# Three-layer compressed interaction network forward pass with a linear output

A Trainium2 kernel in raw Bass, and a series of changes to it. Each change is traced through the code, then its result is given.

The batch is cut into 16 chunks of 512 columns, and iteration i runs layer 1 on chunk i, layer 2 on chunk i - 1 and layer 3 on chunk i - 2, as nine groups in all. DVE multiplies field rows into a ring of three `z` slots, and PE accumulates each layer in its own `y_ps` bank (layer 3's last chunk uses layer 2's); ACT applies bias and ReLU, and DVE sums over the embedding dimension. A split group has most tiles rounded by ACT into `zh`, with the remainder formed by GpSimd or DVE in `zl`, so that PE adds three products per tile; nine of the first ten groups are native and use the fp32 tiles directly. SP issues every load and spreads the output rows of layers 1 and 2 for the next layer, except for part of chunk 0's, which ACT copies directly. Semaphores carry all order between engines, and their wait values come from helpers such as `groups_before`, `dve_tiles_before` and `splits_before`.

## The inputs

The reference program's inputs, by name, type and shape:

~~~text
r_sparse_embed: float32 [512, 32, 16]
L0_rec_W1: float32 [128, 1024]
L0_rec_b1: float32 [128]
L0_rec_W2: float32 [128, 2048]
L0_rec_b2: float32 [128]
L0_rec_W3: float32 [128, 2048]
L0_rec_b3: float32 [128]
L0_rec_Wo: float32 [1, 256]
L0_rec_bo: float32 [1]
~~~

## The kernel

This version passes the check below.

~~~python
from contextlib import ExitStack
import concourse.bass as bass
from concourse import mybir
F32 = mybir.dt.float32
F32R = mybir.dt.float32r
ALU = mybir.AluOpType
ACT = mybir.ActivationFunctionType
AX_X = mybir.AxisListType.X
P = 128
Q = 32
D = 16
BATCH = 512
N = BATCH * D
CH = 512
NCHUNK = N // CH
SAMPLES = CH // D
EARLY = BATCH - SAMPLES
HALF = 64
X_HALF = {1: slice(0, HALF), 2: slice(HALF, P)}
RESULTS = {1: slice(HALF, P), 2: slice(0, HALF), 3: slice(0, P)}
GT = 4
RING = 3
SPLIT = {1: (2,), 2: (3, 3, 3, 3), 3: (3, 3, 3, 3)}
BY_DVE = {1: (1,), 2: (1, 0, 1, 0), 3: (1, 0, 1, 0)}
ZX_BANK = {0: 1, 1: 0, 3: 1, 5: 0, 7: 1}
X_TILE = {1: 2, 2: 3, 3: 3}
POOL_TILE = {1: 3, 2: 1, 3: 1}
QUARTER = {1: 1, 2: 0, 3: 0}
ROWS = 2 * Q
PARTS = 3
ZT = 4
GROUPS = {layer: len(s) for layer, s in SPLIT.items()}
PER_ITER = sum(GROUPS.values())
DVE_PER_ITER = sum(n for by_dve in BY_DVE.values() for n in by_dve)
FIRST = {1: 0, 2: GROUPS[1], 3: GROUPS[1] + GROUPS[2]}
NATIVE = (0, 1, 2, 3, 4, 6, 7, 8, 9)
NATIVE_CUT = 2
BSLOTS = 3
XSLOTS = 2
NAT1 = GT - SPLIT[1][0]
XT = GT + 2
XQ = GT
XREP = GT + 1
LOOP = (4, NCHUNK - 2)
LAYERS = {1: (2, 1, 3), 2: (3, 1, 2)}
DIRECT = {2: (1, 1), 3: (1, 0)}
HALVED = 3
def tile_places(layer):
    native = [(g, t) for g, s in enumerate(SPLIT[layer]) for t in range(GT - s)]
    split = [(g, t) for g, s in enumerate(SPLIT[layer]) for t in range(GT - s, GT)]
    return native, split
def split_part(layer, part):
    if layer == 1:
        return slice(0, sum(SPLIT[1]))
    middle = sum(SPLIT[layer][:GROUPS[layer] // 2])
    return (slice(0, middle), slice(middle, sum(SPLIT[layer])))[part]
def layers_of(i):
    return [layer for layer in in_order(i) if exists(i - layer + 1)]
def in_order(i):
    return LAYERS.get(i, (1, 2, 3)) if isinstance(i, int) else (1, 2, 3)
def positions(i):
    return [FIRST[layer] + g for layer in in_order(i) for g in range(GROUPS[layer])]
def groups_before(i):
    if isinstance(i, int) and (i < 2 or i > NCHUNK):
        return sum(GROUPS[layer] for k in range(i) for layer in layers_of(k))
    return i * PER_ITER + (sum(GROUPS[layer] for k in range(2) for layer in layers_of(k)) - 2 * PER_ITER)
def dve_tiles_before(i):
    if isinstance(i, int) and (i < 3 or i > NCHUNK):
        return sum(by_dve for k in range(i) for *_, by_dve in dve_tiles(k))
    return i * DVE_PER_ITER + (sum(by_dve for k in range(3) for *_, by_dve in dve_tiles(k)) - 3 * DVE_PER_ITER)
def dve_tiles(i):
    order = [(layer, g) for layer in layers_of(i) for g in range(GROUPS[layer])]
    return [(layer, g, 0 if is_native(groups_before(i) + k) else BY_DVE[layer][g])
            for k, (layer, g) in enumerate(order)]
def groups_through(layer, c):
    i = c + layer - 1
    if isinstance(i, int):
        here = layers_of(i)
        return groups_before(i) + sum(GROUPS[k] for k in here[:here.index(layer) + 1])
    return groups_before(i) + FIRST[layer] + GROUPS[layer]
def is_native(q):
    return isinstance(q, int) and q in NATIVE
def splits_before(q):
    return q - natives_before(q)
def natives_before(q):
    return sum(n < q for n in NATIVE) if isinstance(q, int) else len(NATIVE)
def i_is(i, number):
    return isinstance(i, int) and i == number
def exists(chunk):
    return not isinstance(chunk, int) or 0 <= chunk < NCHUNK
def steps(i):
    found, q, e = [], groups_before(i), dve_tiles_before(i)
    for layer, g, by_dve in dve_tiles(i):
        found.append((FIRST[layer] + g, layer, g, q + len(found), e))
        e = e + by_dve
    return found
def parts_of(layer, g):
    by_dve = BY_DVE[layer][g]
    return GT - SPLIT[layer][g], GT + QUARTER[layer] - by_dve, by_dve
def slot_of(i, k):
    return (groups_before(i) + k) % RING if isinstance(i, int) else k % RING
assert groups_before(2) % RING == 0 and PER_ITER % RING == 0
def iterate(engine, body, last):
    for i in range(LOOP[0]):
        body(i)
    with engine.Fori(LOOP[0], LOOP[1]) as i:
        body(i)
    for i in range(LOOP[1], last + 1):
        body(i)
def cin_kernel(nc, xt, pick, w1, w2, w3, cols, bo, out):
    with ExitStack() as ctx:
        def sb(name, shape, dt=F32):
            return ctx.enter_context(nc.sbuf_tensor(name, shape, dt))
        def sem(name):
            return ctx.enter_context(nc.semaphore(name))
        nat = {layer: len(tile_places(layer)[0]) for layer in (1, 2, 3)}
        spl = {layer: len(tile_places(layer)[1]) for layer in (1, 2, 3)}
        w1_sb = sb("w1_sb", [P, 2 * GT + 2, P])
        w_raw = {1: sb("w1_sum", [P, GT * GROUPS[1], P]), 2: sb("w2_raw", [P, GT * GROUPS[2], P]),
                 3: sb("w3_raw", [P, GT * GROUPS[3], P])}
        wh = {layer: sb(f"w{layer}_high", [P, spl[layer], P], F32R) for layer in (1, 2, 3)}
        wl = {layer: sb(f"w{layer}_low", [P, spl[layer], P], F32R) for layer in (1, 2, 3)}
        wq_raw = w1_sb[:, 2 * GT:, :]
        wq = sb("wq", [P, 2, P], F32R)
        cols_sb = sb("cols_sb", [P, 5])
        bo_sb = sb("bo_sb", [1, 1])
        shifted = sb("shifted", [P, XSLOTS * XT * CH])
        b_fac = sb("b_fac", [P, BSLOTS * 8 * CH])
        z = sb("z", [P, RING, ZT, CH])
        zh = sb("zh", [P, RING, PARTS, CH], F32R)
        zl = sb("zl", [P, RING, PARTS, CH], F32R)
        x_out = {layer: sb(f"x{layer}_sb", [P, CH]) for layer in (1, 2)}
        results12 = sb("results12", [P, CH])
        results3 = sb("results3", [P, CH])
        a_rep = {2: sb("a2_rep", [P, 2, CH]), 3: sb("a3_rep", [P, 2, CH])}
        z_fifth = results3
        pick_sb = w_raw[3][0:Q, 0:2 * GT, :]
        pooled12 = sb("pooled12", [P, BATCH + SAMPLES])
        pooled3 = sb("pooled3", [P, BATCH])
        terms = sb("terms", [P, EARLY])
        ones = sb("ones", [P, 1])
        out_sb = sb("out_sb", [1, BATCH])
        def psum(name, shape):
            return ctx.enter_context(nc.psum_tensor(name, shape, F32))
        x_ps = psum("x_ps", [P, CH])
        a_ps = psum("a_ps", [P, 2, CH])
        zx_ps = psum("zx_ps", [P, 2, CH])
        y_ps = {layer: psum(f"y{layer}_ps", [P, CH]) for layer in (1, 2, 3)}
        w1_loaded = sem("w1_loaded")
        w1_rest_loaded = sem("w1_rest_loaded")
        w_loaded = {2: (sem("w2_loaded"), sem("w2_rest_loaded")),
                    3: (sem("w3_loaded"), sem("w3_rest_loaded"))}
        cols_loaded = sem("cols_loaded")
        bo_loaded = sem("bo_loaded")
        w1_summed = sem("w1_summed")
        w1_rest_summed = sem("w1_rest_summed")
        w_rounded = {layer: sem(f"w{layer}_rounded") for layer in (1, 2, 3)}
        w_split = {layer: sem(f"w{layer}_split") for layer in (1, 2, 3)}
        wq_rounded = sem("wq_rounded")
        wq_made = sem("wq_made")
        x0_loaded = sem("x0_loaded")
        x_loaded = sem("x_loaded")
        fields_loaded = sem("fields_loaded")
        pick_loaded = sem("pick_loaded")
        b0_picked = sem("b0_picked")
        b0_made = sem("b0_made")
        b_half_loaded = {c: (sem(f"b{c}_loaded"), sem(f"b{c}_rest_loaded")) for c in range(1, HALVED)}
        b_loaded = sem("b_loaded")
        x_in_psum = sem("x_in_psum")
        a_spread = {2: (sem("a2_0_spread"), sem("a2_1_spread")),
                    3: (sem("a3_0_spread"), sem("a3_1_spread"))}
        a_in_psum = {2: (sem("a2_0_in_psum"), sem("a2_1_in_psum")),
                     3: (sem("a3_0_in_psum"), sem("a3_1_in_psum"))}
        z_native_ready = sem("z_native_ready")
        z_ready = sem("z_ready")
        zh_ready = sem("zh_ready")
        zl_ready = sem("zl_ready")
        zx_ready = sem("zx_ready")
        zxh_ready = sem("zxh_ready")
        zxl_ready = sem("zxl_ready")
        pick_banks = (zx_ps[:, 0, :], zx_ps[:, 1, :], x_ps[:], y_ps[3][:])
        z_fifth_ready = sem("z_fifth_ready")
        group_used = sem("group_used")
        x_ready = {layer: sem(f"x{layer}_ready") for layer in (1, 2)}
        results_ready = {layer: sem(f"results{layer}_ready") for layer in (1, 2, 3)}
        pooled12_done = sem("pooled12_done")
        pooled3_done = sem("pooled3_done")
        zeros_set = sem("zeros_set")
        ones_set = sem("ones_set")
        terms_made = sem("terms_made")
        last_begun = sem("last_begun")
        out_summed = sem("out_summed")
        out_ready = sem("out_ready")
        out_stored = sem("out_stored")
        LAST = (NCHUNK - 1) * ROWS * CH
        X_DMAS, B_DMAS, A_DMAS = 8, 4, (2, 3)
        def bank(layer, c):
            return y_ps[2] if layer == 3 and i_is(c, NCHUNK - 1) else y_ps[layer]
        block = ctx.enter_context(nc.Block())
        @block.sync
        def _(sp):
            def rows_of(c, first, partitions, tiles):
                run = bass.AP(xt.tensor, first * CH, partitions + tiles[:-1] + [[1, LAST + tiles[-1][1]]])
                n = bass.ds(c * (ROWS * CH), tiles[-1][1])
                return run[:, n] if len(tiles) == 1 else run[:, :, n]
            def load_x(c):
                if not isinstance(c, int) or c > 1:
                    sp.wait_ge(x_loaded, (c - 1) * (16 * X_DMAS))
                place = (c % XSLOTS) * (XT * CH)
                loaded = x0_loaded if i_is(c, 0) else x_loaded
                for r in range(P // Q):
                    sp.dma_start(shifted[Q * r:Q * r + Q, bass.ds(place, GT * CH)],
                                 rows_of(c, GT * r, [[CH, Q]], [[1, GT * CH]])).then_inc(loaded, 16)
                    if r > 0 or not i_is(c, 0):
                        load_ends(c, r, place, loaded)
            def load_ends(c, r, place, loaded):
                ends = shifted[Q * r:Q * r + Q, bass.ds(place + XQ * CH, 2 * CH)].rearrange("p (t n) -> p t n", t=2)
                sp.dma_start(ends, rows_of(c, Q // 2, [[CH, Q]], [[Q // 2 * CH, 2], [1, CH]])).then_inc(loaded, 16)
            def load_b(c, parts=None):
                if not isinstance(c, int) or c > HALVED:
                    sp.wait_ge(b_loaded, (c - HALVED) * (16 * B_DMAS))
                if not isinstance(c, int) or c >= BSLOTS:
                    sp.wait_ge(z_native_ready, groups_before(c))
                for j, end, loaded in parts or ((0, 8, b_loaded),):
                    size = (end - j) * CH
                    dst = b_fac[:, bass.ds((c % BSLOTS) * (8 * CH) + j * CH, size)]
                    for m in range(4):
                        sp.dma_start(dst[Q * m:Q * m + Q], rows_of(c, 8 * m + j, [[0, Q]], [[1, size]])
                                     ).then_inc(loaded, 16)
            def spread(layer, c, halves=(0, 1)):
                sp.wait_ge(x_ready[layer], c + 1)
                top = X_HALF[layer].start
                for k, to, rows, count in ((0, 0, 0, 2), (0, 2, 0, 2), (1, 1, 0, 2), (1, 3, 0, 1), (1, 0, 1, 1)):
                    if k in halves:
                        sp.dma_start(a_rep[layer + 1][Q * to:Q * (to + count), k, :],
                                     x_out[layer][top + Q * rows:top + Q * (rows + count), :]
                                     ).then_inc(a_spread[layer + 1][k], 16)
            def load_w(layer, w, part):
                middle = nat[layer] + split_part(layer, 0).stop
                tiles = slice(0, middle) if part == 0 else slice(middle, GT * GROUPS[layer])
                sp.dma_start(w_raw[layer][:, tiles, :], w[:, tiles, :]).then_inc(w_loaded[layer][part], 16)
            def load_b_half(c, j):
                load_b(c, ((4 * j, 4 * j + 4, b_half_loaded[c][j]),))
            load_ends(0, 0, 0, fields_loaded)
            sp.dma_start(pick_sb, pick).then_inc(pick_loaded, 16)
            load_x(0)
            sp.dma_start(w1_sb[:, 0:2 * NAT1], w1[:, 0:2 * NAT1]).then_inc(w1_loaded, 16)
            sp.dma_start(w1_sb[:, 2 * NAT1:], w1[:, 2 * NAT1:]).then_inc(w1_rest_loaded, 16)
            sp.dma_start(cols_sb[:], cols).then_inc(cols_loaded, 16)
            load_w(2, w2, 0)
            load_w(2, w2, 1)
            load_x(1)
            sp.wait_ge(b0_picked, 2 * GT)
            load_w(3, w3, 0)
            load_w(3, w3, 1)
            sp.wait_ge(x_ready[1], 1)
            load_x(2)
            load_b_half(1, 0)
            load_b_half(1, 1)
            spread(2, 0, (1,))
            load_b_half(2, 0)
            spread(1, 1)
            load_b_half(2, 1)
            load_x(3)
            sp.dma_start(bo_sb[:], bo).then_inc(bo_loaded, 16)
            def body(i):
                if i_is(i, 0) or i_is(i, 1):
                    return
                if exists(i):
                    spread(1, i)
                if exists(i + 2):
                    load_x(i + 2)
                if exists(i - 1):
                    spread(2, i - 1)
                if exists(i + 1):
                    load_b(i + 1)
            iterate(sp, body, NCHUNK)
            sp.wait_ge(out_ready, 2)
            sp.dma_start(out.rearrange("b o -> o b"), out_sb[:]).then_inc(out_stored, 16)
            sp.wait_ge(out_stored, 16)
        @block.scalar
        def _(act):
            def x_to_psum(c):
                act.wait_ge(x_loaded, c * (16 * X_DMAS))
                nc.scalar.activation(x_ps[:], shifted[:, bass.ds((c % XSLOTS) * (XT * CH) + XREP * CH, CH)], ACT.Copy
                                     ).then_inc(x_in_psum, 1)
            def a_to_psum(layer, half, c):
                if isinstance(c, int) and c < DIRECT[layer][half]:
                    act.wait_ge(x_ready[layer - 1], c + 1)
                    top = X_HALF[layer - 1].start
                    size = (HALF, Q)[half]
                    for to, row in (((0, 0), (HALF, 0)), ((Q, 0), (2 * Q, Q), (3 * Q, 0), (0, Q)))[half]:
                        copy = nc.scalar.activation(a_ps[to:to + size, half, :],
                                                    x_out[layer - 1][top + row:top + row + size, :], ACT.Copy)
                    copy.then_inc(a_in_psum[layer][half], 1)
                    return
                act.wait_ge(a_spread[layer][half], (c + 1 - DIRECT[layer][half]) * (16 * A_DMAS[half]))
                nc.scalar.activation(a_ps[:, half, :], a_rep[layer][:, half, :], ACT.Copy
                                     ).then_inc(a_in_psum[layer][half], 1)
            def x_to_sbuf(layer, c):
                act.wait_ge(group_used, groups_through(layer, c))
                if i_is(c, 0) and layer == 1:
                    act.wait_ge(cols_loaded, 16)
                x = X_HALF[layer]
                for half in range(2):
                    if isinstance(c, int) and 0 < c <= DIRECT[layer + 1][half]:
                        act.wait_ge(a_in_psum[layer + 1][half], c)
                nc.scalar.activation(x_out[layer][x, :], bank(layer, c)[x, :], ACT.Relu,
                                     bias=cols_sb[x, layer - 1:layer]).then_inc(x_ready[layer], 1)
            def results_to_sbuf(layer, c):
                results, rows = (results12, results12, results3)[layer - 1], RESULTS[layer]
                if layer == 2:
                    act.wait_ge(pooled12_done, c + 1)
                elif not isinstance(c, int) or c > 0:
                    act.wait_ge(pooled12_done if layer == 1 else pooled3_done, c)
                nc.scalar.activation(results[rows, :], bank(layer, c)[rows, :], ACT.Relu,
                                     bias=cols_sb[rows, layer - 1:layer]).then_inc(results_ready[layer], 1)
            def y_to_sbuf(layer, c):
                if layer < 3:
                    x_to_sbuf(layer, c)
                else:
                    act.wait_ge(group_used, groups_through(layer, c))
                results_to_sbuf(layer, c)
            def b_from_psum(half):
                for j in range(GT * half, GT * half + GT):
                    act.wait_ge(b0_picked, j + 1)
                    nc.scalar.activation(b_fac[:, j * CH:(j + 1) * CH], pick_banks[j % GT], ACT.Copy
                                         ).then_inc(b0_made, 1)
            def round_w(layer, part):
                if layer > 1:
                    act.wait_ge(w_loaded[layer][part], 16)
                tiles = split_part(layer, part)
                nc.scalar.activation(wh[layer][:, tiles, :], w_raw[layer][:, nat[layer]:, :][:, tiles, :], ACT.Copy
                                     ).then_inc(w_rounded[layer], 1)
            b_from_psum(0)
            act.wait_ge(w1_rest_summed, 1)
            nc.scalar.activation(wq[:], wq_raw, ACT.Copy).then_inc(wq_rounded, 1)
            round_w(1, 0)
            round_w(2, 0)
            round_w(2, 1)
            def body(i):
                here = {step[0]: (step, k) for k, step in enumerate(steps(i))}
                for pos in positions(i):
                    if pos in here and not is_native(here[pos][0][3]):
                        (pos, layer, g, q, e), k = here[pos]
                        slot, (native, end, by_dve) = slot_of(i, k), parts_of(layer, g)
                        act.wait_ge(z_ready, q + 1)
                        nc.scalar.activation(zh[:, slot, 0:end - native, :], z[:, slot, native:end, :], ACT.Copy
                                             ).then_inc(zh_ready, 1)
                        if by_dve:
                            act.wait_ge(zx_ready, e + 1)
                            nc.scalar.activation(zh[:, slot, end - native, :], zx_ps[:, ZX_BANK[pos], :], ACT.Copy
                                                 ).then_inc(zxh_ready, 1)
                    if i_is(i, 0):
                        if pos == 0:
                            x_to_sbuf(1, 0)
                            a_to_psum(2, 0, 0)
                            b_from_psum(1)
                            a_to_psum(2, 1, 0)
                            results_to_sbuf(1, 0)
                        continue
                    if i_is(i, 1):
                        if pos == 3:
                            round_w(3, 0)
                        if pos == 4:
                            act.wait_ge(b0_made, 2 * GT)
                            x_to_psum(1)
                            round_w(3, 1)
                        if pos == 0:
                            x_to_sbuf(2, 0)
                            a_to_psum(3, 0, 0)
                        continue
                    if i_is(i, 2):
                        if pos == 6:
                            a_to_psum(3, 1, 0)
                            results_to_sbuf(2, 0)
                            y_to_sbuf(1, 1)
                        if pos == 7:
                            act.wait_ge(z_ready, groups_before(2) + 2)
                            a_to_psum(2, 0, 1)
                            x_to_psum(2)
                        if pos == 0:
                            a_to_psum(2, 1, 1)
                        if pos == 2:
                            y_to_sbuf(1, 2)
                        if pos == 4:
                            a_to_psum(2, 0, 2)
                            x_to_psum(3)
                        continue
                    if pos == 0 and i_is(i, NCHUNK):
                        act.wait_ge(z_native_ready, groups_before(i))
                    if pos == 0 and exists(i - 1):
                        a_to_psum(2, 1, i - 1)
                    if pos == 1 and i_is(i, 3):
                        y_to_sbuf(2, 1)
                    if pos == 3 and exists(i - 2):
                        a_to_psum(3, 0, i - 2)
                    if pos == 5 and exists(i - 2):
                        a_to_psum(3, 1, i - 2)
                    if pos == (6 if i_is(i, NCHUNK + 1) else 3) and exists(i - 3):
                        y_to_sbuf(3, i - 3)
                    if pos == 4 and exists(i):
                        y_to_sbuf(1, i)
                    if pos == 5 and exists(i + 1):
                        x_to_psum(i + 1)
                    if pos == 7 and exists(i):
                        a_to_psum(2, 0, i)
                    if pos == (6 if i_is(i, NCHUNK) else 7) and exists(i - 1):
                        y_to_sbuf(2, i - 1)
            iterate(act, body, NCHUNK + 2)
        @block.gpsimd
        def _(pool):
            nc.gpsimd.memset(ones[:], 1.0).then_inc(ones_set, 1)
            nc.gpsimd.memset(pooled3[:], 0.0).then_inc(zeros_set, 1)
            pool.wait_ge(w1_rest_loaded, 16)
            nc.gpsimd.tensor_tensor(w_raw[1][:, NAT1:, :], w1_sb[:, 2 * NAT1:GT + NAT1, :],
                                    w1_sb[:, GT + NAT1:2 * GT, :], ALU.add).then_inc(w1_rest_summed, 1)
            def split_w(layer, part):
                pool.wait_ge(w_rounded[layer], part + 1)
                tiles = split_part(layer, part)
                nc.gpsimd.tensor_tensor(wl[layer][:, tiles, :], w_raw[layer][:, nat[layer]:, :][:, tiles, :],
                                        wh[layer][:, tiles, :].bitcast(F32), ALU.subtract).then_inc(w_split[layer], 1)
            split_w(2, 0)
            split_w(2, 1)
            def body(i):
                for k, (pos, layer, g, q, e) in enumerate(steps(i)):
                    if i_is(i, 1) and pos == 4:
                        split_w(3, 0)
                        split_w(3, 1)
                    if is_native(q):
                        continue
                    slot, (native, end, by_dve) = slot_of(i, k), parts_of(layer, g)
                    pool.wait_ge(zh_ready, splits_before(q) + 1)
                    nc.gpsimd.tensor_tensor(zl[:, slot, 0:end - native, :], z[:, slot, native:end, :],
                                            zh[:, slot, 0:end - native, :].bitcast(F32), ALU.subtract
                                            ).then_inc(zl_ready, 1)
            iterate(pool, body, NCHUNK + 1)
        @block.vector
        def _(dve):
            def pool_dims(results, pooled, rows, block):
                return nc.vector.tensor_reduce(pooled[rows, bass.ds(block * SAMPLES, SAMPLES)],
                                               results[rows, :].rearrange("p (b d) -> p b d", d=D),
                                               AX_X, ALU.add)
            def pool12(i):
                if exists(i):
                    dve.wait_ge(results_ready[1], i + 1)
                if exists(i - 1):
                    dve.wait_ge(results_ready[2], i)
                rows = RESULTS[1] if i_is(i, 0) else RESULTS[2] if i_is(i, NCHUNK) else slice(0, P)
                pool_dims(results12, pooled12, rows, i).then_inc(pooled12_done, 1)
            def early_samples():
                dve.wait_ge(cols_loaded, 16)
                dve.wait_ge(pooled3_done, NCHUNK - 1)
                nc.vector.tensor_scalar(terms[:], pooled3[:, 0:EARLY], cols_sb[:, 4:5], None, ALU.mult
                                        ).then_inc(terms_made, 1)
                dve.wait_ge(pooled12_done, NCHUNK + 1)
                dve.wait_ge(terms_made, 1)
                for rows, first in ((RESULTS[1], 0), (RESULTS[2], SAMPLES)):
                    nc.vector.scalar_tensor_tensor(terms[rows, :], pooled12[rows, first:first + EARLY],
                                                   cols_sb[rows, 3:4], terms[rows, :], ALU.mult, ALU.add
                                                   ).then_inc(terms_made, 1)
            def pool3(c):
                dve.wait_ge(results_ready[3], c + 1)
                pool_dims(results3, pooled3, RESULTS[3], c).then_inc(pooled3_done, 1)
            def multiply(dst, factor, others):
                return nc.vector.tensor_tensor(dst, factor.unsqueeze(1).to_broadcast(list(dst.shape)), others,
                                               ALU.mult)
            def product(i, step, k):
                pos, layer, g, q, e = step
                c, slot, (native, end, by_dve) = i - (layer - 1), slot_of(i, k), parts_of(layer, g)
                if layer == 1:
                    others = shifted[:, bass.ds((c % XSLOTS) * (XT * CH), XT * CH)
                                     ].rearrange("p (t n) -> p t n", t=XT)
                    if is_native(q):
                        factor = others[:, XREP, :]
                        dve.wait_ge(fields_loaded, 16)
                        dve.wait_ge(x0_loaded, 16 * (X_DMAS - 1))
                    else:
                        factor = x_ps[:]
                        dve.wait_ge(x_in_psum, c)
                        dve.wait_ge(x_loaded, c * (16 * X_DMAS))
                else:
                    half, j = divmod(g, GROUPS[layer] // 2)
                    others = b_fac[:, bass.ds((c % BSLOTS) * (8 * CH) + GT * j * CH, GT * CH)
                                   ].rearrange("p (j n) -> p j n", j=GT)
                    if layer == 2 and i_is(c, 0):
                        dve.wait_ge(b0_made, GT * (j + 1))
                    elif layer == 2 and isinstance(c, int) and c < HALVED:
                        dve.wait_ge(b_half_loaded[c][j], 16 * B_DMAS)
                    elif layer == 2 and g == 0:
                        dve.wait_ge(b_loaded, (c - HALVED + 1) * (16 * B_DMAS))
                    factor = a_ps[:, half, :]
                    dve.wait_ge(a_in_psum[layer][half], c + 1)
                if not isinstance(q, int) or q >= RING:
                    dve.wait_ge(group_used, q - (RING - 1))
                if is_native(q):
                    multiply(z[:, slot, 0:NATIVE_CUT, :], factor, others[:, 0:NATIVE_CUT, :]
                             ).then_inc(z_native_ready, 1)
                    if i_is(i, 0):
                        dve.wait_ge(w1_loaded, 16)
                        nc.vector.tensor_tensor(w_raw[1][:, 0:NAT1, :], w1_sb[:, 0:NAT1, :],
                                                w1_sb[:, NAT1:2 * NAT1, :], ALU.add).then_inc(w1_summed, 1)
                    multiply(z[:, slot, NATIVE_CUT:, :], factor, others[:, NATIVE_CUT:GT, :]).then_inc(z_ready, 1)
                    if layer == 1:
                        multiply(z_fifth[:].unsqueeze(1), factor, others[:, XQ:XQ + 1, :]).then_inc(z_fifth_ready, 1)
                    return
                pool = POOL_TILE[layer] if by_dve else native
                multiply(z[:, slot, native:end, :], factor, others[:, pool:pool + end - native, :]).then_inc(z_ready, 1)
                if by_dve:
                    done = e - 1 if pos == 1 else e
                    if not isinstance(e, int) or done > 0:
                        dve.wait_ge(zxl_ready, done)
                    bank = ZX_BANK[pos]
                    multiply(zx_ps[:, bank:bank + 1, :], factor, others[:, X_TILE[layer]:X_TILE[layer] + 1, :]
                             ).then_inc(zx_ready, 1)
                multiply(z[:, slot, 0:native, :], factor, others[:, 0:native, :]).then_inc(z_native_ready, 1)
            def subtract(i, step, k):
                pos, layer, g, q, e = step
                slot, (native, end, by_dve) = slot_of(i, k), parts_of(layer, g)
                dve.wait_ge(zxh_ready, e + 1)
                nc.vector.tensor_tensor(zl[:, slot, end - native, :], zx_ps[:, ZX_BANK[pos], :],
                                        zh[:, slot, end - native, :].bitcast(F32), ALU.subtract
                                        ).then_inc(zxl_ready, 1)
            def body(i):
                here = {s[0]: (s, k) for k, s in enumerate(steps(i))}
                before = None
                for pos in positions(i):
                    if pos in here:
                        product(i, *here[pos])
                    if before in here and before in ZX_BANK and not is_native(here[before][0][3]):
                        subtract(i, *here[before])
                    before = pos
                    if i_is(i, 0):
                        if pos == 0:
                            dve.wait_ge(wq_rounded, 1)
                            nc.vector.tensor_tensor(wq[Q:2 * Q, 0, :], wq_raw[Q:2 * Q, 0, :],
                                                    wq[Q:2 * Q, 0, :].bitcast(F32), ALU.subtract).then_inc(wq_made, 1)
                            dve.wait_ge(w_rounded[1], 1)
                            nc.vector.tensor_tensor(wl[1][:], w_raw[1][:, nat[1]:, :], wh[1][:].bitcast(F32),
                                                    ALU.subtract).then_inc(w_split[1], 1)
                        continue
                    if i_is(i, 1):
                        if pos == 4:
                            pool12(0)
                        if pos == 0:
                            subtract(i, *here[0])
                            break
                        continue
                    if i_is(i, 2):
                        if pos == 8:
                            pool12(1)
                        continue
                    if pos == (4 if i_is(i, 3) else 1) and exists(i - 2):
                        pool12(i - 1)
                    if pos == (7 if i_is(i, NCHUNK + 1) else 5) and exists(i - 3):
                        pool3(i - 3)
                    if pos == 8 and i_is(i, NCHUNK + 1):
                        early_samples()
            iterate(dve, body, NCHUNK + 2)
            dve.wait_ge(out_summed, 1)
            dve.wait_ge(bo_loaded, 16)
            nc.vector.tensor_scalar(out_sb[:, 0:EARLY], y_ps[1][0:1, 0:EARLY], bo_sb[0:1, 0:1], None, ALU.add
                                    ).then_inc(out_ready, 1)
            dve.wait_ge(out_summed, 2)
            nc.vector.tensor_scalar(out_sb[:, EARLY:], y_ps[3][0:1, 0:SAMPLES], bo_sb[0:1, 0:1], None, ALU.add
                                    ).then_inc(out_ready, 1)
        @block.tensor
        def _(pe):
            def dot(column, rows, part, first, start=False, stop=False):
                return nc.tensor.matmul(y_ps[3][0:1, 0:SAMPLES], cols_sb[rows, column:column + 1],
                                        part[rows, first:first + SAMPLES], start=start, stop=stop)
            def pick_b(half):
                for j in range(GT * half, GT * half + GT):
                    if half:
                        pe.wait_ge(b0_made, j - GT + 1)
                    nc.tensor.matmul(pick_banks[j % GT], pick_sb[:, j, :], shifted[0:Q, XREP * CH:(XREP + 1) * CH],
                                     start=True, stop=True).then_inc(b0_picked, 1)
            pe.wait_ge(zeros_set, 1)
            for _ in range(2):
                nc.tensor.matmul(y_ps[2][:], pooled3[:, 0:P], pooled3[:], start=True, stop=True)
            pe.wait_ge(fields_loaded, 16)
            pe.wait_ge(pick_loaded, 16)
            pick_b(0)
            def body(i):
                if i_is(i, 1):
                    pick_b(1)
                for k, (pos, layer, g, q, e) in enumerate(steps(i)):
                    c, slot, (native, end, by_dve) = i - (layer - 1), slot_of(i, k), parts_of(layer, g)
                    y = bank(layer, c)[:]
                    if g == 0 and layer == 3 and i_is(c, NCHUNK - 1):
                        pe.wait_ge(results_ready[2], NCHUNK)
                    elif g == 0 and (not isinstance(c, int) or c > 0):
                        pe.wait_ge(results_ready[layer], c)
                    natives, splits = tile_places(layer)
                    if is_native(q):
                        if layer == 1:
                            pe.wait_ge(w1_summed, 1)
                        else:
                            pe.wait_ge(w_loaded[layer][g // 2], 16)
                        pe.wait_ge(z_native_ready, q + 1)
                        for t in range(GT):
                            if t == NATIVE_CUT:
                                if layer == 1:
                                    pe.wait_ge(w1_rest_summed, 1)
                                pe.wait_ge(z_ready, q + 1)
                            weights = w_raw[layer][:, (natives + splits).index((g, t)), :]
                            mm = nc.tensor.matmul(y, weights, z[:, slot, t, :], start=(g == 0 and t == 0),
                                                  stop=(layer > 1 and g == GROUPS[layer] - 1 and t == GT - 1))
                        if layer == 1:
                            pe.wait_ge(z_fifth_ready, c + 1)
                            mm = nc.tensor.matmul(y, wq_raw[:, 1, :], z_fifth[:], start=False, stop=True)
                        mm.then_inc(group_used, 1)
                        continue
                    if i_is(i, 1) and layer == 1:
                        pe.wait_ge(w_split[1], 1)
                        pe.wait_ge(wq_made, 1)
                    if layer == 2 and i_is(i, 2) and g == 0:
                        pe.wait_ge(w_split[2], 2)
                    if layer == 3 and i_is(i, 3) and g == 0:
                        pe.wait_ge(w_split[3], 2)
                    by_pool = end - native - QUARTER[layer]
                    pool = POOL_TILE[layer] if by_dve else native
                    places = [(t, splits.index((g, pool + t))) for t in range(by_pool)]
                    x_part = end - native
                    x_weights = splits.index((g, X_TILE[layer])) if by_dve else None
                    pe.wait_ge(zh_ready, splits_before(q) + 1)
                    for t, w in places:
                        nc.tensor.matmul(y, wh[layer][:, w, :], zh[:, slot, t, :],
                                         start=(g == 0 and t == 0), stop=False)
                        nc.tensor.matmul(y, wl[layer][:, w, :], zh[:, slot, t, :], start=False, stop=False)
                    if layer == 1:
                        nc.tensor.matmul(y, wq[:, 0, :], zh[:, slot, by_pool, :], start=False, stop=False)
                    if by_dve:
                        pe.wait_ge(zxh_ready, e + 1)
                        for weights in (wh, wl):
                            nc.tensor.matmul(y, weights[layer][:, x_weights, :], zh[:, slot, x_part, :],
                                             start=False, stop=False)
                    pe.wait_ge(z_native_ready, q + 1)
                    for t in range(native):
                        nc.tensor.matmul(y, w_raw[layer][:, natives.index((g, t)), :], z[:, slot, t, :],
                                         start=False, stop=False)
                    last = g == GROUPS[layer] - 1
                    pe.wait_ge(zl_ready, splits_before(q) + 1)
                    for t, w in places:
                        end_here = last and not by_dve and not QUARTER[layer] and t == by_pool - 1
                        mm = nc.tensor.matmul(y, wh[layer][:, w, :], zl[:, slot, t, :], start=False, stop=end_here)
                    if layer == 1:
                        mm = nc.tensor.matmul(y, wq[:, 1, :], zl[:, slot, by_pool, :], start=False,
                                              stop=(last and not by_dve))
                    if by_dve:
                        pe.wait_ge(zxl_ready, e + 1)
                        mm = nc.tensor.matmul(y, wh[layer][:, x_weights, :], zl[:, slot, x_part, :],
                                              start=False, stop=last)
                    mm.then_inc(group_used, 1)
            iterate(pe, body, NCHUNK + 1)
            pe.wait_ge(pooled12_done, NCHUNK + 1)
            pe.wait_ge(results_ready[3], NCHUNK - 1)
            dot(3, RESULTS[1], pooled12, EARLY, start=True).then_inc(last_begun, 1)
            pe.wait_ge(ones_set, 1)
            pe.wait_ge(terms_made, 3)
            nc.tensor.matmul(y_ps[1][0:1, 0:EARLY], ones[:], terms[:], start=True, stop=True).then_inc(out_summed, 1)
            pe.wait_ge(last_begun, 1)
            dot(3, RESULTS[2], pooled12, EARLY + SAMPLES)
            pe.wait_ge(pooled3_done, NCHUNK)
            dot(4, RESULTS[3], pooled3, EARLY, stop=True).then_inc(out_summed, 1)
def tiles_on_host(w, layer):
    native, split = tile_places(layer)
    return w[:, [g * GT + t for g, t in native + split], :]
def kernel(r_sparse_embed, L0_rec_W1, L0_rec_b1, L0_rec_W2, L0_rec_b2, L0_rec_W3, L0_rec_b3,
           L0_rec_Wo, L0_rec_bo):
    import numpy as np
    import concourse.bacc as bacc
    from concourse.bass_utils import run_bass_kernel_spmd as run
    x = np.asarray(r_sparse_embed).reshape(NCHUNK, SAMPLES, Q, D).transpose(0, 2, 1, 3).reshape(NCHUNK, Q, CH)
    roll = np.r_[HALF:P, 0:HALF]
    W1 = np.asarray(L0_rec_W1).reshape(P, Q, Q)
    h = np.arange(Q)[None, :, None]
    shift = (np.arange(4)[None, None, :] + 4 * np.arange(4)[:, None, None])
    w1a = W1[:, h, (h + shift) % Q].transpose(1, 2, 3, 0).reshape(P, 4, P)
    w1b = W1[:, (h + shift) % Q, h].transpose(1, 2, 3, 0).reshape(P, 4, P)
    k = np.arange(Q)
    w1q = np.stack([np.tile(W1[:, k, (k + Q // 2) % Q].T, (4, 1))] * 2, axis=1)
    w1b[:Q, 0], w1q[2 * Q:, 0], w1q[Q:, 1] = 0, 0, 0
    def blocks(W, layer):
        w = np.asarray(W).reshape(P, 2, Q, 4, 8).transpose(3, 2, 1, 4, 0)
        w = np.stack([w[m][:, ::-1] if m % 2 else w[m] for m in range(4)])
        return tiles_on_host(w.reshape(P, 16, P), layer)
    Wo = np.asarray(L0_rec_Wo)[0]
    arrays = {
        "xt": np.concatenate([x, x], axis=1),
        "pick": np.repeat(np.eye(Q, dtype=x.dtype).reshape(Q, 4, 8).transpose(0, 2, 1), Q, axis=2),
        "w1": np.concatenate([w1a[:, :NAT1], w1b[:, :NAT1], w1a[:, NAT1:], w1b[:, NAT1:], w1q], axis=1),
        "w2": blocks(np.asarray(L0_rec_W2)[roll], 2), "w3": blocks(L0_rec_W3, 3),
        "cols": np.stack([np.asarray(L0_rec_b1), np.asarray(L0_rec_b2)[roll], np.asarray(L0_rec_b3),
                          Wo[:P][roll], Wo[P:]], axis=1),
        "bo": np.asarray(L0_rec_bo).reshape(1, 1),
    }
    arrays = {f"{n}_dram": np.ascontiguousarray(a) for n, a in arrays.items()}
    nc = bacc.Bacc("TRN2", target_bir_lowering=False, num_devices=1)
    args = [nc.dram_tensor(n, a.shape, F32, kind="ExternalInput").ap() for n, a in arrays.items()]
    args.append(nc.dram_tensor("out_dram", (BATCH, 1), F32, kind="ExternalOutput").ap())
    cin_kernel(nc, *args)
    return run(nc, [arrays], core_ids=[0]).results[0]["out_dram"]
~~~

## The check

Each version is built for the chip and then run in the instruction-level simulator with its race detector on. The run must end, and the outputs must be finite and agree with the reference within bounds. A version can fail by a data race (a PSUM bank conflict among them), a semaphore race, a deadlock, NaN or inf, wrong values, a read of memory that it has not written, or a refusal by the build. The simulator fills memory that was never written with NaN and refuses most reads of bytes that still belong to an earlier tile.

## Change 1, to the kernel above

~~~diff
--- before.py
+++ after.py
@@ -33,7 +33,7 @@
 PER_ITER = sum(GROUPS.values())
 DVE_PER_ITER = sum(n for by_dve in BY_DVE.values() for n in by_dve)
 FIRST = {1: 0, 2: GROUPS[1], 3: GROUPS[1] + GROUPS[2]}
-NATIVE = (0, 1, 2, 3, 4, 6, 7, 8, 9)
+NATIVE_GROUPS = 3
 NATIVE_CUT = 2
 BSLOTS = 3
 XSLOTS = 2
@@ -65,9 +65,9 @@
         return sum(GROUPS[layer] for k in range(i) for layer in layers_of(k))
     return i * PER_ITER + (sum(GROUPS[layer] for k in range(2) for layer in layers_of(k)) - 2 * PER_ITER)
 def dve_tiles_before(i):
-    if isinstance(i, int) and (i < 3 or i > NCHUNK):
+    if isinstance(i, int) and (i < 2 or i > NCHUNK):
         return sum(by_dve for k in range(i) for *_, by_dve in dve_tiles(k))
-    return i * DVE_PER_ITER + (sum(by_dve for k in range(3) for *_, by_dve in dve_tiles(k)) - 3 * DVE_PER_ITER)
+    return i * DVE_PER_ITER + (sum(by_dve for k in range(2) for *_, by_dve in dve_tiles(k)) - 2 * DVE_PER_ITER)
 def dve_tiles(i):
     order = [(layer, g) for layer in layers_of(i) for g in range(GROUPS[layer])]
     return [(layer, g, 0 if is_native(groups_before(i) + k) else BY_DVE[layer][g])
@@ -79,11 +79,7 @@
         return groups_before(i) + sum(GROUPS[k] for k in here[:here.index(layer) + 1])
     return groups_before(i) + FIRST[layer] + GROUPS[layer]
 def is_native(q):
-    return isinstance(q, int) and q in NATIVE
-def splits_before(q):
-    return q - natives_before(q)
-def natives_before(q):
-    return sum(n < q for n in NATIVE) if isinstance(q, int) else len(NATIVE)
+    return isinstance(q, int) and q < NATIVE_GROUPS
 def i_is(i, number):
     return isinstance(i, int) and i == number
 def exists(chunk):
@@ -363,7 +359,6 @@
                         if pos == 3:
                             round_w(3, 0)
                         if pos == 4:
-                            act.wait_ge(b0_made, 2 * GT)
                             x_to_psum(1)
                             round_w(3, 1)
                         if pos == 0:
@@ -376,7 +371,6 @@
                             results_to_sbuf(2, 0)
                             y_to_sbuf(1, 1)
                         if pos == 7:
-                            act.wait_ge(z_ready, groups_before(2) + 2)
                             a_to_psum(2, 0, 1)
                             x_to_psum(2)
                         if pos == 0:
@@ -424,13 +418,14 @@
             split_w(2, 1)
             def body(i):
                 for k, (pos, layer, g, q, e) in enumerate(steps(i)):
+                    if is_native(q):
+                        continue
                     if i_is(i, 1) and pos == 4:
                         split_w(3, 0)
+                    if i_is(i, 2) and pos == 5:
                         split_w(3, 1)
-                    if is_native(q):
-                        continue
                     slot, (native, end, by_dve) = slot_of(i, k), parts_of(layer, g)
-                    pool.wait_ge(zh_ready, splits_before(q) + 1)
+                    pool.wait_ge(zh_ready, q - NATIVE_GROUPS + 1)
                     nc.gpsimd.tensor_tensor(zl[:, slot, 0:end - native, :], z[:, slot, native:end, :],
                                             zh[:, slot, 0:end - native, :].bitcast(F32), ALU.subtract
                                             ).then_inc(zl_ready, 1)
@@ -596,7 +591,7 @@
                         if layer == 1:
                             pe.wait_ge(w1_summed, 1)
                         else:
-                            pe.wait_ge(w_loaded[layer][g // 2], 16)
+                            pe.wait_ge(w_loaded[layer][0], 16)
                         pe.wait_ge(z_native_ready, q + 1)
                         for t in range(GT):
                             if t == NATIVE_CUT:
@@ -604,8 +599,7 @@
                                     pe.wait_ge(w1_rest_summed, 1)
                                 pe.wait_ge(z_ready, q + 1)
                             weights = w_raw[layer][:, (natives + splits).index((g, t)), :]
-                            mm = nc.tensor.matmul(y, weights, z[:, slot, t, :], start=(g == 0 and t == 0),
-                                                  stop=(layer > 1 and g == GROUPS[layer] - 1 and t == GT - 1))
+                            mm = nc.tensor.matmul(y, weights, z[:, slot, t, :], start=(g == 0 and t == 0), stop=False)
                         if layer == 1:
                             pe.wait_ge(z_fifth_ready, c + 1)
                             mm = nc.tensor.matmul(y, wq_raw[:, 1, :], z_fifth[:], start=False, stop=True)
@@ -614,16 +608,16 @@
                     if i_is(i, 1) and layer == 1:
                         pe.wait_ge(w_split[1], 1)
                         pe.wait_ge(wq_made, 1)
-                    if layer == 2 and i_is(i, 2) and g == 0:
+                    if layer == 2 and i_is(i, 1) and g == 2:
                         pe.wait_ge(w_split[2], 2)
-                    if layer == 3 and i_is(i, 3) and g == 0:
-                        pe.wait_ge(w_split[3], 2)
+                    if layer == 3 and i_is(i, 2) and g in (0, 2):
+                        pe.wait_ge(w_split[3], g // 2 + 1)
                     by_pool = end - native - QUARTER[layer]
                     pool = POOL_TILE[layer] if by_dve else native
                     places = [(t, splits.index((g, pool + t))) for t in range(by_pool)]
                     x_part = end - native
                     x_weights = splits.index((g, X_TILE[layer])) if by_dve else None
-                    pe.wait_ge(zh_ready, splits_before(q) + 1)
+                    pe.wait_ge(zh_ready, q - NATIVE_GROUPS + 1)
                     for t, w in places:
                         nc.tensor.matmul(y, wh[layer][:, w, :], zh[:, slot, t, :],
                                          start=(g == 0 and t == 0), stop=False)
@@ -640,7 +634,7 @@
                         nc.tensor.matmul(y, w_raw[layer][:, natives.index((g, t)), :], z[:, slot, t, :],
                                          start=False, stop=False)
                     last = g == GROUPS[layer] - 1
-                    pe.wait_ge(zl_ready, splits_before(q) + 1)
+                    pe.wait_ge(zl_ready, q - NATIVE_GROUPS + 1)
                     for t, w in places:
                         end_here = last and not by_dve and not QUARTER[layer] and t == by_pool - 1
                         mm = nc.tensor.matmul(y, wh[layer][:, w, :], zl[:, slot, t, :], start=False, stop=end_here)
~~~

The native groups shrink to the first three, split counts become `q - NATIVE_GROUPS`, two ACT waits go, and the `split_w(3, 1)` call and the `w_split` waits move. Two things are to be checked: whether ACT's remaining waits order earlier accesses of `x_ps` and `a_ps` before `x_to_psum(1)` and `a_to_psum(2, 0, 1)` overwrite them, and whether each `w_split` wait precedes PE's first use of those low weights.

`pick_banks[2]` is `x_ps[:]`, which `b_from_psum` reads at `j` 2 and 6. Group 3 is now split, so at iteration 1, `pos` 3, ACT waits for `z_ready` of 4. DVE raises it to 4 only after group 2 passed `dve.wait_ge(b0_made, GT * (j + 1))` with 8, which takes all eight copies. Both reads therefore precede `x_to_psum(1)`. `a_to_psum(2, 0, 1)` overwrites the half of `a_ps` that groups 6 and 7 read. Group 8 is split, so ACT first waits for `z_ready` of 9, raised by a multiply behind all of group 7's; the Trainium skill, page "PSUM — Partial Sum Buffer", calls VectorE's queue strict FIFO.

Layer 2's first split group is 3, `g` 2, where PE waits for `w_split[2]` of 2; GpSimd makes both calls before its loop. Group 4 is split, so `split_w(3, 0)` is reached and writes low tiles 0 to 5. `split_w(3, 1)` at group 6 writes 6 to 11. PE waits for 1 at `g` 0 and 2 at `g` 2; `g` 0 and 1 read tiles of the first half, `g` 2 and 3 tiles of the second.

Verdict: it passes the check.

Result: the version passed the check.

## Change 2, to the kernel above

This one passes the check and is taken as given; a later change starts from it.

~~~diff
--- before.py
+++ after.py
@@ -81,9 +81,7 @@
 def is_native(q):
     return isinstance(q, int) and q in NATIVE
 def splits_before(q):
-    return q - natives_before(q)
-def natives_before(q):
-    return sum(n < q for n in NATIVE) if isinstance(q, int) else len(NATIVE)
+    return q - sum(n < q for n in NATIVE) if isinstance(q, int) else q - len(NATIVE)
 def i_is(i, number):
     return isinstance(i, int) and i == number
 def exists(chunk):
~~~

## Change 3, on top of change 1

~~~diff
--- before.py
+++ after.py
@@ -33,7 +33,7 @@
 PER_ITER = sum(GROUPS.values())
 DVE_PER_ITER = sum(n for by_dve in BY_DVE.values() for n in by_dve)
 FIRST = {1: 0, 2: GROUPS[1], 3: GROUPS[1] + GROUPS[2]}
-NATIVE_GROUPS = 3
+NATIVE_GROUPS = 5
 NATIVE_CUT = 2
 BSLOTS = 3
 XSLOTS = 2
@@ -359,6 +359,7 @@
                         if pos == 3:
                             round_w(3, 0)
                         if pos == 4:
+                            act.wait_ge(b0_made, 2 * GT)
                             x_to_psum(1)
                             round_w(3, 1)
                         if pos == 0:
@@ -418,12 +419,11 @@
             split_w(2, 1)
             def body(i):
                 for k, (pos, layer, g, q, e) in enumerate(steps(i)):
-                    if is_native(q):
-                        continue
                     if i_is(i, 1) and pos == 4:
                         split_w(3, 0)
-                    if i_is(i, 2) and pos == 5:
                         split_w(3, 1)
+                    if is_native(q):
+                        continue
                     slot, (native, end, by_dve) = slot_of(i, k), parts_of(layer, g)
                     pool.wait_ge(zh_ready, q - NATIVE_GROUPS + 1)
                     nc.gpsimd.tensor_tensor(zl[:, slot, 0:end - native, :], z[:, slot, native:end, :],
@@ -591,7 +591,7 @@
                         if layer == 1:
                             pe.wait_ge(w1_summed, 1)
                         else:
-                            pe.wait_ge(w_loaded[layer][0], 16)
+                            pe.wait_ge(w_loaded[layer][g // 2], 16)
                         pe.wait_ge(z_native_ready, q + 1)
                         for t in range(GT):
                             if t == NATIVE_CUT:
@@ -599,7 +599,8 @@
                                     pe.wait_ge(w1_rest_summed, 1)
                                 pe.wait_ge(z_ready, q + 1)
                             weights = w_raw[layer][:, (natives + splits).index((g, t)), :]
-                            mm = nc.tensor.matmul(y, weights, z[:, slot, t, :], start=(g == 0 and t == 0), stop=False)
+                            mm = nc.tensor.matmul(y, weights, z[:, slot, t, :], start=(g == 0 and t == 0),
+                                                  stop=(layer == 2 and g == GROUPS[2] - 1 and t == GT - 1))
                         if layer == 1:
                             pe.wait_ge(z_fifth_ready, c + 1)
                             mm = nc.tensor.matmul(y, wq_raw[:, 1, :], z_fifth[:], start=False, stop=True)
@@ -608,7 +609,7 @@
                     if i_is(i, 1) and layer == 1:
                         pe.wait_ge(w_split[1], 1)
                         pe.wait_ge(wq_made, 1)
-                    if layer == 2 and i_is(i, 1) and g == 2:
+                    if layer == 2 and i_is(i, 2) and g == 0:
                         pe.wait_ge(w_split[2], 2)
                     if layer == 3 and i_is(i, 2) and g in (0, 2):
                         pe.wait_ge(w_split[3], g // 2 + 1)
~~~

The native groups grow from three to five, with the `b0_made`, `w_loaded` and `w_split` waits, the `split_w(3, 1)` call and the stop flag adjusted to match. Two things are to be checked: whether `b_from_psum` has finished with `x_ps` before `x_to_psum(1)` writes it, and whether both `split_w(3, ...)` calls run before PE's waits on `w_split[3]` need them.

`x_ps` is `pick_banks[2]`. PE writes it at `j` 2 and 6, and ACT copies it out each time after `act.wait_ge(b0_picked, j + 1)`. The two `b_from_psum` calls make eight copies, each adding 1 to `b0_made`. Groups 3 and 4 are native now, so ACT meets no `z_ready` wait at iteration 1, `pos` 3 or 4. The line `act.wait_ge(b0_made, 2 * GT)` asks for 8, every increment there is, directly ahead of `x_to_psum(1)`. Both reads are complete when the write starts.

In `steps(1)`, `pos` 4 is group 4, and GpSimd tests it before `if is_native(q):`, so both `split_w(3, ...)` calls are issued. They need `w_rounded[3]` of 1 and 2, which ACT supplies at `pos` 3 and 4 of the same iteration; ACT's waits there are on `w_loaded[3]`, `b0_made` and `x_loaded`, none of which GpSimd raises. Part 0 fills low tiles 0 to 5 and part 1 fills 6 to 11. In iteration 2 PE waits for `w_split[3]` of 1 at `g` 0 and 2 at `g` 2, which both calls satisfy.

Verdict: it passes the check.

Result: the version passed the check.

## Change 4, on top of change 3

~~~diff
--- before.py
+++ after.py
@@ -359,7 +359,6 @@
                         if pos == 3:
                             round_w(3, 0)
                         if pos == 4:
-                            act.wait_ge(b0_made, 2 * GT)
                             x_to_psum(1)
                             round_w(3, 1)
                         if pos == 0:
@@ -419,11 +418,12 @@
             split_w(2, 1)
             def body(i):
                 for k, (pos, layer, g, q, e) in enumerate(steps(i)):
+                    if is_native(q):
+                        continue
                     if i_is(i, 1) and pos == 4:
                         split_w(3, 0)
+                    if i_is(i, 2) and pos == 5:
                         split_w(3, 1)
-                    if is_native(q):
-                        continue
                     slot, (native, end, by_dve) = slot_of(i, k), parts_of(layer, g)
                     pool.wait_ge(zh_ready, q - NATIVE_GROUPS + 1)
                     nc.gpsimd.tensor_tensor(zl[:, slot, 0:end - native, :], z[:, slot, native:end, :],
~~~

ACT's `b0_made` wait before `x_to_psum(1)` is dropped, GpSimd's native skip moves ahead of the `split_w` calls, and `split_w(3, 1)` moves to iteration 2. Two things are to be checked: whether the reads of `x_ps` in `b_from_psum(1)` are ordered before `x_to_psum(1)` overwrites it, and whether both halves of `wl[3]` are written before PE passes its `w_split[3]` waits.

In iteration 0, `b_from_psum(1)` copies `pick_banks[2]`, which is `x_ps[:]`, at `j` 6 and raises `b0_made` to 7. `x_to_psum(1)`, at iteration 1, `pos` 4, writes the same bank. Between them ACT waits on `b0_picked` up to 8, `x_ready[1]` of 1, `w_loaded[3][0]` and `x_loaded`. `x_ready[1]` comes from `x_to_sbuf(1, 0)`, ahead of that read. `w_loaded[3][0]` follows `b0_picked` of 8, and `pick_b(1)` asks for `b0_made` of 4 at most, the first call's copies. The `x_loaded` of 128 comes from `load_x(1)`, since `load_x(2)` itself waits for that count. Groups 1 to 4 are native, so ACT has no `z_ready` wait there. No semaphore says that the `j` 6 read has ended, and position in ACT's queue is not completion: the write of `x_ps` races with it.

The second place fails too. Group 4 takes the `continue`, `split_w(3, 0)` is never issued, and PE would use unwritten low tiles at group 6. That comes later: PE must first finish group 5, whose `zh` copy stands behind `x_to_psum(1)` on ACT.

Verdict: it fails with a data race.

Result: the version failed with a data race.

~~~text
RaceCondition: Single-core race (core 0)
WRITE(x_ps) without proper synchronization with prior op READ(x_ps) which is Activation instruction #14, but this WRITE is only synchronized with Activation instructions through #9.
Prior Instruction I-403 : ACT Activation wait:S[b0_picked]>=7 out=[dt.float32@b_fac_set+3072:[[12288, 128], [1, 512]]] in=[dt.float32@x_ps_set:[[512, 128], [1, 512]], 0, 1, 0] func=ActivationFunctionType.Copy  update:S[b0_made]++1
Current Instruction I-415 : ACT Activation wait:S[x_loaded]>=128 out=[dt.float32@x_ps_set:[[512, 128], [1, 512]]] in=[dt.float32@shifted_set+5632:[[6144, 128], [1, 512]], 0, 1, 0] func=ActivationFunctionType.Copy  update:S[x_in_psum]++1
~~~

## Change 5, on top of change 2

~~~diff
--- before.py
+++ after.py
@@ -65,9 +65,9 @@
         return sum(GROUPS[layer] for k in range(i) for layer in layers_of(k))
     return i * PER_ITER + (sum(GROUPS[layer] for k in range(2) for layer in layers_of(k)) - 2 * PER_ITER)
 def dve_tiles_before(i):
-    if isinstance(i, int) and (i < 3 or i > NCHUNK):
+    if isinstance(i, int) and (i < 2 or i > NCHUNK):
         return sum(by_dve for k in range(i) for *_, by_dve in dve_tiles(k))
-    return i * DVE_PER_ITER + (sum(by_dve for k in range(3) for *_, by_dve in dve_tiles(k)) - 3 * DVE_PER_ITER)
+    return i * DVE_PER_ITER + (sum(by_dve for k in range(2) for *_, by_dve in dve_tiles(k)) - 2 * DVE_PER_ITER)
 def dve_tiles(i):
     order = [(layer, g) for layer in layers_of(i) for g in range(GROUPS[layer])]
     return [(layer, g, 0 if is_native(groups_before(i) + k) else BY_DVE[layer][g])
~~~

In `dve_tiles_before`, the exact count now covers iterations below 2 instead of 3, and the linear formula starts from iteration 2. Two things are to be checked: whether iteration 2 contributes exactly `DVE_PER_ITER` tiles given the groups in `NATIVE`, and whether the resulting `e` matches the increments actually made to `zx_ready`, `zxh_ready` and `zxl_ready` from iteration 3 on.

Iteration 2 runs layer 3 as groups 6 to 9, layer 1 as group 10 and layer 2 as groups 11 to 14. `NATIVE` holds 6 to 9, and `dve_tiles` gives a native group 0, so the iteration has 0 + 1 + 2 = 3 tiles, while `DVE_PER_ITER` is 5. Iteration 1 has one, from group 5, and iteration 0 none. Before iteration 3 the true count is 4; the formula now gives 15 + 1 - 10 = 6.

By then `subtract` has run for groups 5, 10, 11 and 13, so `zxl_ready` is 4, as are `zx_ready` and `zxh_ready`. At iteration 3, `pos` 0, `e` is 6 and DVE executes `dve.wait_ge(zxl_ready, done)` with 6. Only `subtract` raises `zxl_ready`, and the next one sits behind this wait on DVE's own queue, so 4 is final. The multiply that would raise `zx_ready` is also behind it: ACT waits for `zx_ready` of 7, and PE waits for `zxh_ready` of 7, which ACT must raise. DVE blocks itself, ACT waits on DVE, and PE waits on ACT.

Verdict: it deadlocks.

Result: the version deadlocked.

~~~text
DeadlockException: Deadlock detected!
simulate(): machine quiescent with 37 timeline(s) still parked — deadlock:
  core 0 I-1047: parked on SemWait { wait: SyncWait { sync_type: semaphore, id: 144, ant_name: Some("zxl_ready"), wait_mode: sem_ge_imm, wait_value: Some(6), wait_reg: None }, receive_overhead_ns: 7 }
  core 0 I-1048: parked on DeviceAcquire { device: Engine { engine: DVE, component: WAIT_STAGE }, role: OTHER, parts: DeviceParts { mask: 65535, mode: 0 } }
  core 0 I-1051: parked on DeviceAcquire { device: Engine { engine: DVE, component: WAIT_STAGE }, role: OTHER, parts: DeviceParts { mask: 65535, mode: 0 } }
  core 0 I-139: parked on SemWait { wait: SyncWait { sync_type: semaphore, id: 148, ant_name: Some("x2_ready"), wait_mode: sem_ge_imm, wait_value: Some(2), wait_reg: None }, receive_overhead_ns: 0 }
[cut]
~~~
